# A change to a kernel

A Trainium2 kernel in raw Bass. Each change is traced through the code before it is run; then its result is given, and at the end why.

## The inputs

The reference program's inputs, by name, type and shape:

~~~text
L0_attn_x: float32 [1, 1024, 256]
L0_attn_wq: float32 [256, 256]
L0_attn_wk: float32 [256, 256]
L0_attn_wv: float32 [256, 256]
L0_attn_wo: float32 [256, 256]
L0_ffn_gate_weight: float32 [64, 256]
L0_ffn_w_gate: float32 [64, 256, 96]
L0_ffn_w_up: float32 [64, 256, 96]
L0_ffn_w_down: float32 [64, 96, 256]
~~~

## The kernel

This version passes the check below. Parts that the changes do not touch are left out, as marked.

~~~python
from contextlib import ExitStack
import concourse.bass as bass
from concourse import mybir
F32 = mybir.dt.float32
F32R = mybir.dt.float32r
BF16 = mybir.dt.bfloat16
I32 = mybir.dt.int32
U32 = mybir.dt.uint32
ALU = mybir.AluOpType
ACT = mybir.ActivationFunctionType
AX = mybir.AxisListType
P = 128
N = 1024
D = 256
NT = N // P
DC = D // P
H = 16
DK = D // H
HG = 4
G = H // HG
VW = 32
E = 64
K = 8
I = 96
ROW = D + 1 + 2 * K
TOK, EXP, WGT = D, D + 1, D + 1 + K
MASKED = -1.0e30
TAKEN = -3.0e38
EPS = 1e-5
LN_FIRST = 2
PAIRS = N * K
U = 4
STEPS = (PAIRS // P + E) // U
TILES = STEPS * U + 4
NY = U
A_BANKS = (6, 7)
STAGE_DMAS = 5
A_STEPS = ((0, 1), (2,), (3,), (4,), (5,), (6,), (7,), ())
def a_units(i):
    width = (i + 1) * P
    return [(0, width)] if width <= 512 else [(0, 512), (512, width - 512)]
def halves(kt):
    return [(max(kt * P, lo), lo + 512) for lo in (0, 512) if kt * P < lo + 512]
def build(nc, x, cos, sin, w_in, w_out, w_gu, w_down, out):
    ctx = ExitStack()
    with ctx:
        def sb(name, shape, dt=F32):
            return ctx.enter_context(nc.sbuf_tensor(name, shape, dt))
        def sem(name):
            return ctx.enter_context(nc.semaphore(name))
        def dram(name, shape, dt=F32):
            return nc.dram_tensor(name, shape, dt).ap()
        WIN = 3 * D + E
        qk_parts = dram("qk_parts", [2, 2 * D, N])
        slots = dram("slots", [PAIRS + P, ROW])
# ... lines 56 to 60 left out
        w_in_sb = sb("w_in_sb", [P, DC, WIN])
# ... lines 62 to 77 left out
        rope_c = sb("rope_c", [P, 2, 2 * D])
# ... lines 79 to 82 left out
        v_aug = sb("v_aug", [P, NT, H, VW])
# ... lines 84 to 89 left out
        probs = sb("probs", [P, 2, HG, N])
# ... lines 91 to 110 left out
        n_i = sb("n_i", [P, 2, E], I32)
        n_e = sb("n_e", [P, E])
        t_end = sb("t_end", [P, E])
# ... lines 114 to 119 left out
        spread = sb("spread", [P, 3, P])
        tile_row = sb("tile_row", [1, 2, TILES], I32)
        tile_exp = sb("tile_exp", [P, TILES])
        tile_out = sb("tile_out", [P, TILES])
        steps_f = sb("steps_f", [P, 1], I32)
        steps_i = sb("steps_i", [P, 1], I32)
        def part_of(flat, n, width, rows_=P):
            return flat[0:rows_, n * width:(n + 1) * width]
        w_in_flat = w_in_sb[:, :, :].rearrange("p c n -> p (c n)")
        rope_c_flat = rope_c[:, :, :].rearrange("p b n -> p (b n)")
        rope_s_flat = rope_s[:, :, :].rearrange("p b n -> p (b n)")
        qk_rot_flat = qk_rot[:, :, :].rearrange("p b n -> p (b n)")
        hidden_sb = sb("hh", [I, 2 * P])
        xg = [sb(f"xg{u}", [P, ROW]) for u in range(U)]
        wgu = [part_of(w_in_flat, u, DC * 2 * I).rearrange("p (c i) -> p c i", c=DC) for u in range(U)]
        wdn = [part_of(rope_c_flat, u, D, I) for u in range(U)]
        y_sb = [part_of(rope_s_flat, u, D) for u in range(U)]
        xgT = [part_of(qk_rot_flat, u, D) for u in range(2)]
        th = [part_of(qk_rot_flat, 4 + u, P, I) for u in range(2)]
        sg = [part_of(qk_rot_flat, 6 + u, P, I) for u in range(2)]
        hh = [part_of(hidden_sb, u, P, I) for u in range(2)]
        w_junk = [sb(f"w_junk{u}", [P, K]) for u in range(U)]
        w_slot = [sb(f"w_slot{u}", [P, 1]) for u in range(U)]
        dst = [sb(f"dst{u}", [P, 1], I32) for u in range(U)]
        ps = ctx.enter_context(nc.psum_tensor("ps", [P, 8, 512], F32))
        s_x = [sem(f"x_loaded{t}") for t in range(NT)]
        s_w = sem("weights_loaded")
# ... lines 147 to 174 left out
        s_pv = sem("pv_done")
# ... lines 176 to 193 left out
        s_xg = [sem(f"tile_rows{u}") for u in range(U)]
        s_wt = [sem(f"tile_weights{u}") for u in range(U)]
        s_T = sem("tile_transposed")
        s_Te = sem("tile_xT_ready")
        s_gu = sem("tile_gate_up")
        s_th = sem("tile_tanh")
        s_sg = sem("tile_silu")
        s_h = sem("tile_hidden")
        s_dn = sem("tile_down")
        s_meta = sem("tile_destinations")
        s_y = sem("tile_result")
        s_add = [sem(f"tile_added{u}") for u in range(U)]
        s_yl = [sem(f"sums_loaded{j}") for j in range(NY)]
        s_yp = sem("partial_sum")
        s_turn = sem("tile_may_be_added")
        s_all = sem("all_added")
        s_fin = [sem(f"final_sum{i}") for i in range(2)]
        s_out = sem("stored")
        CONSTS = 8
# ... lines 213 to 223 left out
        def b_no(g, kt, j):
            return (g * NT + kt) * HG + j
        def sum_buf(j):
            return probs[:, j // 2, 2 * (j % 2):2 * (j % 2) + 2, :].rearrange("p a (t d) -> p (a t) d", d=D)
        block = ctx.enter_context(nc.Block())
        @block.sync
        def _(sp):
# ... lines 231 to 239 left out
            for j in range(NY):
                for r in range(0, N + P, 3 * P):
                    sp.dma_start(y_acc[j][r:r + 3 * P, :].rearrange("(p a) d -> p (a d)", a=3),
                                 zero[:, :]).then_inc(s_zeroed, 16)
            sp.dma_start(slots[PAIRS:PAIRS + P, :], zero[:, 0:ROW]).then_inc(s_zeroed, 16)
            for t in range(NT):
                for w, (tile, ready) in enumerate(((part_hi, s_hi), (part_lo, s_lo))):
# ... lines 247 to 250 left out
            def stage(g):
                if g >= 2:
                    sp.wait_ge(s_bp, b_no(g - 2, NT - 1, HG - 1) + 1)
                for j in range(HG):
                    f = (g * HG + j) * DK
                    q, k = qk_parts[:, f:f + DK, :], qk_parts[:, D + f:D + f + DK, :]
                    qd, kd = qz[:, g % 2, j, :].bitcast(F32), kz[:, g % 2, j, :].bitcast(F32)
                    for dst_rows, src in ((qd[0:32], q), (qd[32:64], q), (kd[0:32], k),
                                          (kd[32:48], k[1]), (kd[48:64], k[0])):
                        sp.dma_start(dst_rows, src).then_inc(s_staged[g % 2], 16)
            def place_negmax(g):
                sp.wait_ge(s_neg, g + 1)
                if g < 2:
                    sp.wait_ge(s_clear, 16 * 8)
                for r, src in ((96, neg_hi), (97, neg_lo)):
                    sp.dma_start(qz[r:r + 1, g % 2, :, :].bitcast(F32).rearrange("o h (i q) -> o (h i) q", q=P),
                                 src[:, g % 2, :].bitcast(F32)).then_inc(s_negd[g % 2], 16)
# ... lines 268 to 272 left out
            for g in range(1, G):
                place_negmax(g)
                if g + 1 < G:
                    stage(g + 1)
            sp.wait_ge(s_zeroed, 16 * (3 * NY + 1))
            sp.wait_ge(s_res, NT)
            sp.dma_start(y_acc[0][0:N, :].rearrange("(t p) d -> p t d", p=P), x_sb[:, :, :]).then_inc(s_resd, 16)
            sp.wait_ge(s_table, 1)
            sp.wait_ge(s_scat, 16 * NT * K)
            count = sp.value_load(steps_i[0:1, 0:1], min_val=0, max_val=STEPS)
            def load(n, u, reuse):
                first = sp.value_load(tile_row[0:1, 0, bass.ds(n, 1)], min_val=0, max_val=PAIRS)
                expert = sp.value_load(tile_row[0:1, 1, bass.ds(n, 1)], min_val=0, max_val=E - 1)
                if reuse is not None:
                    sp.wait_ge(s_T, reuse + 1)
                    sp.wait_ge(s_meta, reuse + 1)
                sp.dma_start(xg[u][:, :], slots[bass.ds(first, P), :]).then_inc(s_xg[u], 16)
                if reuse is not None:
                    sp.wait_ge(s_dn, reuse + 1)
                sp.dma_start(wgu[u][:, :, :].rearrange("p c i -> p (c i)"),
                             w_gu[bass.ds(expert, 1), :, :].rearrange("a p i -> (a p) i")).then_inc(s_wt[u], 16)
                sp.dma_start(wdn[u][:, :],
                             w_down[bass.ds(expert, 1), :, :].rearrange("a p i -> (a p) i")).then_inc(s_wt[u], 16)
            load(0, 0, None)
            load(1, 1, None)
            load(2, 2, None)
            load(3, 3, None)
            with sp.Fori(0, STEPS) as s:
                with sp.If(s < count):
                    for u in range(U):
                        load(s * U + U + u, u, s * U + u)
            for j in range(NY):
                sp.wait_ge(s_all, 1)
                sp.dma_start(sum_buf(j), y_acc[j][0:N, :].rearrange("(t p) d -> p t d", p=P)).then_inc(s_yl[j], 16)
            sp.wait_ge(s_fin[0], 1)
# ... lines 308 to 313 left out
        def _(pool):
            chained = [0]
            def link(ins):
                chained[0] += 1
                ins.then_inc(s_pchain, 1)
                pool.wait_ge(s_pchain, chained[0])
# ... lines 320 to 342 left out
            pool.iota(part[:, :], [[N, 2]], base=0, channel_multiplier=1,
                      allow_small_or_imprecise_dtypes=True).then_inc(s_const, 1)
            link(pool.memset(v_aug[:, :, :, DK:VW], 0.0))
            pool.memset(v_aug[:, :, :, DK:DK + 1], 1.0).then_inc(s_const, 1)
            for t in range(NT):
                pool.wait_ge(s_rope, 3 * (t + 1))
                if t >= 2:
                    pool.wait_ge(s_qkT, t - 1)
                pool.tensor_tensor(qk_rot[:, t % 2, :], rope_c[:, t % 2, :], rope_s[:, t % 2, :],
                                   ALU.add).then_inc(s_rot, 1)
            pool.wait_ge(s_route, 1)
            pool.wait_ge(s_sloti, 1)
            for t in range(NT):
                for k in range(K):
                    pool.indirect_dma_start(slots[:, :], bass.IndirectOffsetOnAxis(ap=slot_i[:, t, k:k + 1], axis=0),
                                            rows[:, t, :], None).then_inc(s_scat, 16)
            pool.wait_ge(s_resd, 16)
            pool.wait_ge(s_zeroed, 16 * (3 * NY + 1))
            def add(n, u, before):
                pool.wait_ge(s_y, n + 1)
                if before is not None:
                    pool.wait_ge(s_add[u], 16 * before)
                pool.sem_inc(s_turn, 1)
                pool.indirect_dma_start(y_acc[u][:, :], bass.IndirectOffsetOnAxis(ap=dst[u][:, 0:1], axis=0),
                                        y_sb[u][:, :], None, compute_op=ALU.add).then_inc(s_add[u], 16)
            count = pool.value_load(steps_i[0:1, 0:1], min_val=0, max_val=STEPS)
            add(0, 0, None)
            with pool.Fori(0, STEPS) as s:
                with pool.If(s < count):
                    for u in range(1, U + 1):
                        add(s * U + u, u % U, s if u < U else s + 1)
            pool.wait_ge(s_add[0], count * 16 + 16)
            for u in range(1, U):
                pool.wait_ge(s_add[u], count * 16)
            pool.sem_inc(s_all, 1)
            for j in range(NY):
                pool.wait_ge(s_yl[j], 16)
            h = slice(NT // 2, NT)
            link(pool.tensor_tensor(sum_buf(2)[:, h], sum_buf(2)[:, h], sum_buf(3)[:, h], ALU.add))
            pool.drain().then_inc(s_yp, 1)
        @block.scalar
        def _(act):
            act.dma_start(cos_sb[:, :, :], cos).then_inc(s_w, 16)
            act.dma_start(sin_sb[:, :, :], sin).then_inc(s_w, 16)
            act.dma_start(w_in_sb[:, :, :], w_in.rearrange("(c p) n -> p c n", p=P)).then_inc(s_w, 16)
            act.dma_start(w_out_sb[:, :, :], w_out.rearrange("(c p) n -> p c n", p=P)).then_inc(s_w, 16)
            def xT_out(t):
                act.wait_ge(s_xT, t + 1)
                act.activation(xnT[:, :, t * P:(t + 1) * P],
                               ps[:, t % 2, 0:DC * P].rearrange("p (c n) -> p c n", n=P), ACT.Copy).then_inc(s_xTe, 1)
            def v_out(t):
                act.wait_ge(s_proj, t + 1)
                act.activation(v_aug[:, t, :, 0:DK], ps[:, 4 + t % 2, 0:D].rearrange("p (h c) -> p h c", c=DK), ACT.Copy)
                act.activation(logits[:, t, :], ps[:, 4 + t % 2, D:D + E], ACT.Copy).then_inc(s_vlog, 1)
            def hi_out(t):
                act.wait_ge(s_qkT, t + 1)
                if t >= 2:
                    act.wait_ge(s_parts[t % 2], 32 * (t // 2))
                act.activation(part_hi[:, t % 2, :], ps[:, 6 + t % 2, :], ACT.Copy).then_inc(s_hi, 1)
            xT_out(0)
            for t in range(NT):
# ... lines 404 to 409 left out
            def exps(g, kt, j):
                n = b_no(g, kt, j)
                act.wait_ge(s_bp, n + 1)
                if kt * HG + j >= 2 * HG or g > 0:
                    act.wait_ge(s_pv, g * NT + kt - 1)
                act.activation(probs[:, kt % 2, j, kt * P:N],
                               ps[:, 2 * (n % 2):2 * (n % 2) + 2, :].rearrange("p a b -> p (a b)")[:, kt * P:N],
                               ACT.Exp, scale=DK ** -0.5).then_inc(s_be, 1)
            def att_out(g):
                act.wait_ge(s_pv, (g + 1) * NT)
                if g >= 1:
                    act.wait_ge(s_ap, a_no[("post", g - 1, 1)] + 1)
                act.activation(att_raw[:, :], ps[:, 4:6, :].rearrange("p a b -> p (a b)"), ACT.Copy).then_inc(s_acc, 1)
            for g in range(G):
                for kt in range(NT):
# ... lines 425 to 432 left out
            for t in range(NT):
                act.wait_ge(s_aT, t + 1)
                act.activation(attT[:, :, t * P:(t + 1) * P],
                               ps[:, t % 2, 0:DC * P].rearrange("p (c n) -> p c n", n=P), ACT.Copy).then_inc(s_aTe, 1)
            act.wait_ge(s_table, 1)
            count = act.value_load(steps_i[0:1, 0:1], min_val=0, max_val=STEPS)
            def tanh(n, b, reuse):
                act.wait_ge(s_gu, n + 1)
                if reuse:
                    act.wait_ge(s_h, n - 1)
                act.activation(th[b][:, :], ps[0:I, 2 + b, 0:P], ACT.Tanh, scale=0.5).then_inc(s_th, 1)
            def result(n, u, b, added):
                act.wait_ge(s_dn, n + 1)
                act.wait_ge(s_meta, n + 1)
                if added is not None:
                    act.wait_ge(s_add[u], 16 * added)
                act.activation(y_sb[u][:, :], ps[:, 4 + b, 0:D], ACT.Copy, scale=w_slot[u][:, 0:1]).then_inc(s_y, 1)
            tanh(0, 0, False)
            with act.Fori(0, STEPS) as s:
                with act.If(s < count):
                    for u in range(1, U + 1):
                        n = s * U + u
                        tanh(n, u % 2, u >= 2)
                        result(n - 1, (u - 1) % U, (u - 1) % 2, s)
            result(count * U, 0, 0, count)
        @block.tensor
        def _(pe):
            def x_transpose(t):
                pe.wait_ge(s_xn, t + 1)
                if t >= 2:
                    pe.wait_ge(s_xTe, t - 1)
                for c in range(DC):
                    last = pe.transpose(ps[:, t % 2, c * P:(c + 1) * P], rows[:, t, c * P:(c + 1) * P], ident[:, :])
                last.then_inc(s_xT, 1)
            def project(t):
                pe.wait_ge(s_xTe, t + 1)
                if t >= 2:
                    pe.wait_ge(s_rope, 3 * (t - 1))
                    pe.wait_ge(s_vlog, t - 1)
                for bank, lo, hi in ((4, 2 * D, WIN), (2, 0, 2 * D)):
                    for c in range(DC):
                        last = pe.matmul(ps[:, bank + t % 2, 0:hi - lo], xnT[:, c, t * P:(t + 1) * P],
                                         w_in_sb[:, c, lo:hi], start=(c == 0), stop=(c == DC - 1))
                last.then_inc(s_proj, 1)
            def qk_transpose(t):
                pe.wait_ge(s_rot, t + 1)
                if t >= 2:
                    pe.wait_ge(s_lo, t - 1)
                for b in range(4):
                    last = pe.transpose(ps[:, 6 + t % 2, b * P:(b + 1) * P], qk_rot[:, t % 2, b * P:(b + 1) * P],
                                        ident[:, :])
                last.then_inc(s_qkT, 1)
# ... lines 485 to 505 left out
            def a_free(key):
                n = a_no[key]
                if n >= 2:
                    pe.wait_ge(s_ad, n - 1)
                elif n == 0:
                    pe.wait_ge(s_lo, NT)
                return ps[:, A_BANKS[n % 2], :]
            def max_scores(g, i, j):
                for u, (lo, width) in enumerate(a_units(i)):
                    bank = a_free(("max", g, i, j, u))
                    pe.matmul(bank[:, 0:width], qz[0:96, g % 2, j, i * P:(i + 1) * P],
                              kz[0:96, g % 2, j, lo:lo + width], start=True, stop=True).then_inc(s_ap, 1)
            def neg_transpose(g):
                key = ("neg", g)
                bank = a_free(key)
                pe.wait_ge(s_mx, g + 1)
                pe.transpose(bank[0:HG * NT, 0:P], mx[:, g % 2, :, :].rearrange("p h i -> p (h i)"),
                             ident[:, :]).then_inc(s_ap, 1)
# ... lines 524 to 538 left out
            def pv(g, kt):
                pe.wait_ge(s_be, b_no(g, kt, HG - 1) + 1)
                if kt == 0 and g >= 1:
                    pe.wait_ge(s_acc, g)
                for lo, hi in halves(kt):
                    for j in range(HG):
                        last = pe.matmul(ps[VW * j:VW * (j + 1), 4 + lo // 512, lo % 512:(hi - 1) % 512 + 1],
                                         v_aug[:, kt, g * HG + j, :], probs[:, kt % 2, j, lo:hi],
                                         start=(kt == 0), stop=True,
                                         skip_group_check=True)
                last.then_inc(s_pv, 1)
            def post(g, q):
                bank = a_free(("post", g, q))
                pe.wait_ge(s_acc, g + 1)
                for t in range(4):
                    last = pe.transpose(bank[:, t * P:(t + 1) * P], att_raw[:, (4 * q + t) * P:(4 * q + t + 1) * P],
                                        ident[:, :])
                last.then_inc(s_ap, 1)
# ... lines 557 to 582 left out
            pe.matmul(ps[:, 4, 0:3 * P], ones[:, :], spread[:, :, :].rearrange("p a b -> p (a b)"),
                      start=True, stop=True).then_inc(s_spread2, 1)
            pe.wait_ge(s_att, 2 * G)
            for t in range(NT + 1):
# ... lines 587 to 592 left out
                if t >= 1:
# ... lines 594 to 597 left out
                    for c in range(DC):
                        last = pe.matmul(ps[:, 2 + o % 2, 0:D], attT[:, c, o * P:(o + 1) * P], w_out_sb[:, c, :],
                                         start=(c == 0), stop=(c == DC - 1))
                    last.then_inc(s_op, 1)
            pe.wait_ge(s_aTe, NT)
            pe.wait_ge(s_res, NT)
            pe.wait_ge(s_table, 1)
            count = pe.value_load(steps_i[0:1, 0:1], min_val=0, max_val=STEPS)
            def transpose_rows(n, u, b, turn, reuse):
                pe.wait_ge(s_xg[u], 16 * turn + 16)
                if reuse:
                    pe.wait_ge(s_Te, n - 1)
                for c in range(DC):
                    last = pe.transpose(ps[:, b, c * P:(c + 1) * P], xg[u][:, c * P:(c + 1) * P], ident[:, :])
                last.then_inc(s_T, 1)
            def gate_up(n, u, b, turn, reuse):
                pe.wait_ge(s_Te, n + 1)
                pe.wait_ge(s_wt[u], 32 * turn + 32)
                if reuse:
                    pe.wait_ge(s_h, n - 1)
                for w in range(2):
                    for c in range(DC):
                        last = pe.matmul(ps[0:I, 2 + b, w * P:(w + 1) * P], wgu[u][:, c, w * I:(w + 1) * I],
                                         xgT[b][:, c * P:(c + 1) * P], start=(c == 0), stop=(c == DC - 1))
                last.then_inc(s_gu, 1)
            def down(n, u, b, reuse):
                pe.wait_ge(s_h, n + 1)
                if reuse:
                    pe.wait_ge(s_y, n - 1)
                pe.matmul(ps[:, 4 + b, 0:D], hh[b][:, :], wdn[u][:, :], start=True, stop=True).then_inc(s_dn, 1)
            transpose_rows(0, 0, 0, 0, False)
            gate_up(0, 0, 0, 0, False)
            transpose_rows(1, 1, 1, 0, False)
            with pe.Fori(0, STEPS) as s:
                with pe.If(s < count):
                    for u in range(1, U + 1):
                        n = s * U + u
                        gate_up(n, u % U, u % 2, s if u < U else s + 1, u >= 2)
                        down(n - 1, (u - 1) % U, (u - 1) % 2, u >= 3)
                        transpose_rows(n + 1, (u + 1) % U, (u + 1) % 2, s if u + 1 < U else s + 1, True)
            down(count * U, 0, 0, False)
        @block.vector
        def _(dve):
            chained = [0]
            def link(ins):
                chained[0] += 1
                ins.then_inc(s_vchain, 1)
                dve.wait_ge(s_vchain, chained[0])
            def measure(t):
                dve.wait_ge(s_x[t], 16)
                link(dve.bn_stats(stats[:, t, :], x_sb[:, t, :]))
                link(dve.bn_aggr(moments[:, t, :], stats[:, t, :]))
                dve.tensor_scalar(var_eps[:, t:t + 1], moments[:, t, 1:2], EPS, None, ALU.add).then_inc(s_var, 1)
            def normalise(t):
                dve.wait_ge(s_rstd, 1 if t < LN_FIRST else 2)
                dve.tensor_scalar(rows[:, t, 0:D], x_sb[:, t, :], moments[:, t, 0:1], rstd[:, t:t + 1],
                                  ALU.subtract, ALU.mult).then_inc(s_xn, 1)
            def rotate(t):
                dve.wait_ge(s_proj, t + 1)
# ... lines 657 to 660 left out
                def table(tab):
                    return tab[:, t, :].rearrange("p (a c) -> p a c", a=1).to_broadcast([P, heads, DK])
                dve.tensor_tensor(rope_c[:, t % 2, :].rearrange("p (h c) -> p h c", c=DK), qk, table(cos_sb),
                                  ALU.mult).then_inc(s_rope, 1)
                for odd in range(2):
                    dve.tensor_tensor(rope_s[:, t % 2, :].rearrange("p (h c) -> p h c", c=DK)[:, :, odd::2],
                                      qk[:, :, 1 - odd::2], table(sin_sb)[:, :, odd::2], ALU.mult).then_inc(s_rope, 1)
            def lo_out(t):
                dve.wait_ge(s_hi, t + 1)
                if t >= 2:
                    dve.wait_ge(s_parts[t % 2], 32 * (t // 2))
                dve.tensor_tensor(part_lo[:, t % 2, :], ps[:, 6 + t % 2, :], part_hi[:, t % 2, :].bitcast(F32),
                                  ALU.subtract).then_inc(s_lo, 1)
# ... lines 674 to 695 left out
            link(last)
            dve.tensor_scalar(chosen[:, :, :], replaced[:, :, :], TAKEN, None, ALU.is_equal).then_inc(s_chosen, 1)
            dve.tensor_tensor(top_d[:, :, :], top_v[:, :, :], top_v[:, :, 0:1].to_broadcast([P, NT, K]),
                              ALU.subtract).then_inc(s_d, 1)
            dve.tensor_copy(rows[:, :, EXP:EXP + K], top_i[:, :, :])
            link(dve.tensor_copy(rows[:, :, TOK:TOK + 1], tok_i[:, :].rearrange("p (t a) -> p t a", a=1)))
            def count_and_map():
# ... lines 703 to 713 left out
                link(last)
                dve.tensor_scalar(slot_i[:, :, :], slot_f[:, :, :], -1.0, None, ALU.add).then_inc(s_sloti, 1)
            def weights():
                dve.wait_ge(s_e, 1)
                link(dve.tensor_reduce(top_s[:, :], top_e[:, :, :], AX.X, ALU.add))
                link(dve.reciprocal(top_r[:, :], top_s[:, :]))
                dve.scalar_tensor_tensor(rows[:, :, WGT:WGT + K], top_e[:, :, :], 0.5,
                                         top_r[:, :].rearrange("p (t a) -> p t a", a=1).to_broadcast([P, NT, K]),
                                         ALU.mult, ALU.mult).then_inc(s_route, 1)
            def tile_columns():
                link(dve.tensor_scalar(n_i[:, 0, :], cnt[:, :], float(P - 1), None, ALU.add))
                link(dve.tensor_scalar(n_i[:, 1, :], n_i[:, 0, :], 7, None, ALU.arith_shift_right))
                link(dve.tensor_scalar(n_e[:, :], n_i[:, 1, :], 1.0, None, ALU.max))
                link(dve.tensor_tensor_scan(t_end[:, :], ones[:, 0:E], n_e[:, :], 0.0, ALU.mult, ALU.add))
                dve.tensor_scalar(steps_f[:, :], t_end[:, E - 1:E], 2.0, None, ALU.add)
                link(dve.tensor_tensor(t_beg[:, :], t_end[:, :], n_e[:, :], ALU.subtract))
                dve.tensor_scalar(steps_i[:, :], steps_f[:, :], 2, None, ALU.arith_shift_right)
                dve.scalar_tensor_tensor(shift_e[:, :], t_beg[:, :], -float(P), base_e[:, :], ALU.mult, ALU.add)
                dve.tensor_scalar(is_le[:, 0, :], t_beg[:, :], part[:, 0:1], None, ALU.is_le)
                link(dve.tensor_scalar(is_le[:, 1, :], t_end[:, :], part[:, 0:1], None, ALU.is_le))
                dve.tensor_reduce(col[:, 0:1], is_le[:, 1, :], AX.X, ALU.add)
                link(dve.tensor_tensor(hot[:, :], is_le[:, 0, :], is_le[:, 1, :], ALU.subtract))
                dve.tensor_tensor_reduce(junk_e[:, 0, :], hot[:, :], shift_e[:, :], 1.0, 0.0, ALU.mult, ALU.add,
                                         col[:, 1:2])
                link(dve.tensor_tensor_reduce(junk_e[:, 1, :], hot[:, :], end_e[:, :], 1.0, 0.0, ALU.mult, ALU.add,
                                              col[:, 2:3]))
                dve.tensor_scalar(col[:, 3:4], col[:, 0:1], float(E - 1), None, ALU.min)
                link(dve.scalar_tensor_tensor(col[:, 4:5], part[:, 0:1], float(P), col[:, 1:2], ALU.mult, ALU.add))
                link(dve.tensor_scalar(col[:, 4:5], col[:, 4:5], float(PAIRS), None, ALU.min))
                link(dve.tensor_tensor(col[:, 5:6], col[:, 2:3], col[:, 4:5], ALU.subtract))
                for a, c in enumerate((4, 3, 5)):
                    last = dve.tensor_scalar(spread[:, a, :], ident[:, :], col[:, c:c + 1], None, ALU.mult)
                last.then_inc(s_spread, 1)
            def tables():
                link(dve.memset(tile_row[:, 0, :], PAIRS))
                dve.memset(tile_row[:, 1, :], 0)
                dve.memset(tile_exp[:, :], 0.0)
                link(dve.tensor_copy(tile_out[:, :], part[:, 1:2].to_broadcast([P, TILES])))
                dve.wait_ge(s_spread2, 1)
                dve.tensor_copy(tile_row[0:1, 0, 0:P], ps[0:1, 4, 0:P])
                dve.tensor_copy(tile_row[0:1, 1, 0:P], ps[0:1, 4, P:2 * P])
                dve.tensor_copy(tile_exp[:, 0:P], ps[:, 4, P:2 * P])
                dve.tensor_scalar(tile_out[:, 0:P], ps[:, 4, 2 * P:3 * P], part[:, 0:1], part[:, 1:2],
                                  ALU.is_le, ALU.mult).then_inc(s_table, 1)
            def use_max(g, i, j):
                for u, (lo, width) in enumerate(a_units(i)):
                    n = a_no[("max", g, i, j, u)]
                    bank = ps[:, A_BANKS[n % 2], 0:width]
                    dve.wait_ge(s_ap, n + 1)
                    if lo + width == (i + 1) * P:
                        dve.tensor_tensor_reduce(bank, bank, mask_qk[:, 512 - width:512], 1.0, TAKEN,
                                                 ALU.add, ALU.max, mx[:, g % 2, j, i:i + 1]).then_inc(s_ad, 1)
                    else:
                        dve.reduce_max(mx_low[:, g % 2, j, i - 4:i - 3], bank, AX.X).then_inc(s_ad, 1)
            def use_neg(g):
                dve.wait_ge(s_ad, a_no[("neg", g)])
                dve.tensor_tensor(mx[:, g % 2, :, 4:8], mx[:, g % 2, :, 4:8], mx_low[:, g % 2, :, :],
                                  ALU.max).then_inc(s_mx, 1)
                n = a_no[("neg", g)]
                dve.wait_ge(s_ap, n + 1)
                bank = ps[0:HG * NT, A_BANKS[n % 2], 0:P]
                link(dve.tensor_scalar(neg_hi[:, g % 2, :], bank, -1.0, None, ALU.mult))
                dve.scalar_tensor_tensor(neg_lo[:, g % 2, :], bank, -1.0, neg_hi[:, g % 2, :].bitcast(F32),
                                         ALU.mult, ALU.subtract).then_inc(s_neg, 1)
                dve.wait_ge(s_neg, g + 1)
                dve.sem_inc(s_ad, 1)
            def use_post(g, q):
                n = a_no[("post", g, q)]
                dve.wait_ge(s_ap, n + 1)
                bank = ps[:, A_BANKS[n % 2], :].rearrange("p (t h c) -> p t h c", h=HG, c=VW)
                link(dve.reciprocal(rec[:, :, :].rearrange("p t (h a) -> p t h a", a=1), bank[:, :, :, DK:DK + 1]))
                dve.tensor_tensor(
                    att[:, 4 * q:4 * q + 4, g * HG * DK:(g + 1) * HG * DK].rearrange("p t (h c) -> p t h c", c=DK),
                    bank[:, :, :, 0:DK],
                    rec[:, :, :].rearrange("p t (h a) -> p t h a", a=1).to_broadcast([P, 4, HG, DK]),
                    ALU.mult).then_inc(s_att, 1)
                dve.wait_ge(s_att, 2 * g + q + 1)
                dve.sem_inc(s_ad, 1)
# ... lines 792 to 809 left out
            for t in range(NT):
                dve.wait_ge(s_op, t + 1)
                dve.tensor_tensor(x_sb[:, t, :], ps[:, 2 + t % 2, 0:D], x_sb[:, t, :], ALU.add).then_inc(s_res, 1)
            dve.wait_ge(s_table, 1)
            count = dve.value_load(steps_i[0:1, 0:1], min_val=0, max_val=STEPS)
            def meta(n, u, turn, added):
                dve.wait_ge(s_xg[u], 16 * turn + 16)
                if added is not None:
                    dve.wait_ge(s_add[u], 16 * added)
                dve.scalar_tensor_tensor(w_junk[u][:, :], xg[u][:, EXP:EXP + K], tile_exp[:, bass.ds(n, 1)],
                                         xg[u][:, WGT:WGT + K], ALU.is_equal, ALU.mult, accum_out=w_slot[u][:, 0:1])
                dve.tensor_tensor(dst[u][:, 0:1], xg[u][:, TOK:TOK + 1], tile_out[:, bass.ds(n, 1)],
                                  ALU.max).then_inc(s_meta, 1)
            def rows_out(n, b, reuse):
                dve.wait_ge(s_T, n + 1)
                if reuse:
                    dve.wait_ge(s_gu, n - 1)
                dve.tensor_copy(xgT[b][:, :], ps[:, b, 0:DC * P]).then_inc(s_Te, 1)
            def hidden(n, b, reuse):
                dve.wait_ge(s_th, n + 1)
                dve.scalar_tensor_tensor(sg[b][:, :], th[b][:, :], 1.0, ps[0:I, 2 + b, 0:P],
                                         ALU.add, ALU.mult).then_inc(s_sg, 1)
                dve.wait_ge(s_sg, n + 1)
                if reuse:
                    dve.wait_ge(s_dn, n - 1)
                dve.tensor_tensor(hh[b][:, :], sg[b][:, :], ps[0:I, 2 + b, P:2 * P], ALU.mult).then_inc(s_h, 1)
            rows_out(0, 0, False)
            rows_out(1, 1, False)
            hidden(0, 0, False)
            meta(0, 0, 0, None)
            with dve.Fori(0, STEPS) as s:
                with dve.If(s < count):
                    for u in range(1, U + 1):
                        n = s * U + u
                        rows_out(n + 1, (u + 1) % 2, True)
                        hidden(n, u % 2, u >= 2)
                        meta(n, u % U, s if u < U else s + 1, s if u < U else s + 1)
            for j in range(NY):
                dve.wait_ge(s_yl[j], 16)
            a, b = slice(0, NT // 2), slice(NT // 2, NT)
            link(dve.tensor_tensor(sum_buf(0)[:, a], sum_buf(0)[:, a], sum_buf(1)[:, a], ALU.add))
            link(dve.tensor_tensor(sum_buf(0)[:, a], sum_buf(0)[:, a], sum_buf(2)[:, a], ALU.add))
            dve.tensor_tensor(sum_buf(0)[:, a], sum_buf(0)[:, a], sum_buf(3)[:, a], ALU.add).then_inc(s_fin[0], 1)
            link(dve.tensor_tensor(sum_buf(0)[:, b], sum_buf(0)[:, b], sum_buf(1)[:, b], ALU.add))
            dve.wait_ge(s_yp, 1)
            dve.tensor_tensor(sum_buf(0)[:, b], sum_buf(0)[:, b], sum_buf(2)[:, b], ALU.add).then_inc(s_fin[1], 1)
def kernel(**inputs):
    import numpy as np
# ... lines 858 to 862 left out
    cos = np.repeat(np.cos(ang), 2, axis=1).astype(f32)
    sin = np.repeat(np.sin(ang), 2, axis=1).astype(f32) * np.tile(np.array([-1, 1], f32), DK // 2)
    def by_tile(a):
        return np.ascontiguousarray(a.reshape(NT, P, DK).transpose(1, 0, 2))
    a = {k: np.asarray(v) for k, v in inputs.items()}
    w_in = np.concatenate([a["L0_attn_wq"].T, a["L0_attn_wk"].T, a["L0_attn_wv"].T, a["L0_ffn_gate_weight"].T], 1)
    gu = np.concatenate([a["L0_ffn_w_gate"], a["L0_ffn_w_up"]], 2)
    gu = gu.reshape(E, DC, P, 2 * I).transpose(0, 2, 1, 3).reshape(E, P, DC * 2 * I)
    arrays = {
        "x": a["L0_attn_x"].reshape(N, D), "cos": by_tile(cos), "sin": by_tile(sin), "w_in": w_in,
        "w_out": a["L0_attn_wo"].T, "w_gu": gu, "w_down": a["L0_ffn_w_down"],
    }
    arrays = {k: np.ascontiguousarray(v) for k, v in arrays.items()}
    nc = bacc.Bacc("TRN2", target_bir_lowering=False, num_devices=1)
    args = [nc.dram_tensor(k, v.shape, mybir.dt.from_np(v.dtype), kind="ExternalInput").ap() for k, v in arrays.items()]
    out = nc.dram_tensor("out", (N, D), F32, kind="ExternalOutput").ap()
    build(nc, *args, out)
    r = run_bass_kernel_spmd(nc, [arrays], core_ids=[0])
    return r.results[0]["out"].reshape(1, N, D)
~~~

## The check

Each version is built for the chip and then run in the instruction-level simulator with its race detector on. The run must end, and the outputs must be finite and agree with the reference within bounds. A version can fail by a data race, a semaphore race, a deadlock, NaN or inf, wrong values, a read of memory that it has not written, or a refusal by the build. The simulator fills memory that was never written with NaN and refuses most reads of bytes that still belong to an earlier tile. The race detector takes semaphore waits and drains, with what follows from them, as order. Queue order serves between TensorE's matmuls and transposes, except in the row-tile case below; on another engine it does not order a compute instruction's write after an earlier compute instruction's read, whatever the distance. It also counts as data races, when nothing orders them, two engines on one PSUM bank and 32-partition quadrant, reads included; two matmuls from different row tiles of one tiling mode into one bank and quadrant; and two Pool instructions in which different Q7 cores both read or both write the same 16 partitions, the cores being counted from each operand's start partition. A wait on an engine's compute instruction covers its earlier compute instructions. Most reads of SBUF or PSUM bytes last written under another tensor's name are refused, padding included.

## Change 1, to the kernel above

~~~diff
--- before.py
+++ after.py
@@ -24,15 +24,17 @@
 I = 96
 ROW = D + 1 + 2 * K
 TOK, EXP, WGT = D, D + 1, D + 1 + K
+W_ROW = DC * 2 * I + D
 MASKED = -1.0e30
 TAKEN = -3.0e38
 EPS = 1e-5
 LN_FIRST = 2
 PAIRS = N * K
-U = 4
+U = 8
 STEPS = (PAIRS // P + E) // U
-TILES = STEPS * U + 4
-NY = U
+MIN_STEPS = E // U
+TILES = STEPS * U + U
+NY = 4
 A_BANKS = (6, 7)
 STAGE_DMAS = 5
 A_STEPS = ((0, 1), (2,), (3,), (4,), (5,), (6,), (7,), ())
@@ -41,7 +43,10 @@
     return [(0, width)] if width <= 512 else [(0, 512), (512, width - 512)]
 def halves(kt):
     return [(max(kt * P, lo), lo + 512) for lo in (0, 512) if kt * P < lo + 512]
-def build(nc, x, cos, sin, w_in, w_out, w_gu, w_down, out):
+def wait_turn(eng, semaphore, value):
+    if not isinstance(value, int) or value > 0:
+        eng.wait_ge(semaphore, value)
+def build(nc, x, cos, sin, w_in, w_out, w_exp, out):
     ctx = ExitStack()
     with ctx:
         def sb(name, shape, dt=F32):
@@ -125,22 +130,23 @@
         steps_i = sb("steps_i", [P, 1], I32)
         def part_of(flat, n, width, rows_=P):
             return flat[0:rows_, n * width:(n + 1) * width]
-        w_in_flat = w_in_sb[:, :, :].rearrange("p c n -> p (c n)")
-        rope_c_flat = rope_c[:, :, :].rearrange("p b n -> p (b n)")
+        v_flat = v_aug[:, :, :, :].rearrange("p t h c -> p (t h c)")
+        probs_flat = probs[:, :, :, :].rearrange("p b h n -> p (b h n)")
         rope_s_flat = rope_s[:, :, :].rearrange("p b n -> p (b n)")
         qk_rot_flat = qk_rot[:, :, :].rearrange("p b n -> p (b n)")
-        hidden_sb = sb("hh", [I, 2 * P])
-        xg = [sb(f"xg{u}", [P, ROW]) for u in range(U)]
-        wgu = [part_of(w_in_flat, u, DC * 2 * I).rearrange("p (c i) -> p c i", c=DC) for u in range(U)]
-        wdn = [part_of(rope_c_flat, u, D, I) for u in range(U)]
-        y_sb = [part_of(rope_s_flat, u, D) for u in range(U)]
+        xg = [part_of(v_flat, u, ROW) for u in range(U)]
+        w_all = [part_of(probs_flat, u, W_ROW) for u in range(U)]
+        wgu = [w[:, 0:DC * 2 * I].rearrange("p (c i) -> p c i", c=DC) for w in w_all]
+        wdn = [w[0:I, DC * 2 * I:W_ROW] for w in w_all]
+        y_sb = [part_of(rope_s_flat, u, D) for u in range(NY)]
         xgT = [part_of(qk_rot_flat, u, D) for u in range(2)]
         th = [part_of(qk_rot_flat, 4 + u, P, I) for u in range(2)]
         sg = [part_of(qk_rot_flat, 6 + u, P, I) for u in range(2)]
-        hh = [part_of(hidden_sb, u, P, I) for u in range(2)]
-        w_junk = [sb(f"w_junk{u}", [P, K]) for u in range(U)]
-        w_slot = [sb(f"w_slot{u}", [P, 1]) for u in range(U)]
-        dst = [sb(f"dst{u}", [P, 1], I32) for u in range(U)]
+        hidden_sb = sb("hidden_sb", [I, 2 * P])
+        hh = [hidden_sb[:, u * P:(u + 1) * P] for u in range(2)]
+        w_junk = [sb(f"w_junk{u}", [P, K]) for u in range(NY)]
+        w_slot = [sb(f"w_slot{u}", [P, 1]) for u in range(NY)]
+        dst = [sb(f"dst{u}", [P, 1], I32) for u in range(NY)]
         ps = ctx.enter_context(nc.psum_tensor("ps", [P, 8, 512], F32))
         s_x = [sem(f"x_loaded{t}") for t in range(NT)]
         s_w = sem("weights_loaded")
@@ -202,7 +208,7 @@
         s_dn = sem("tile_down")
         s_meta = sem("tile_destinations")
         s_y = sem("tile_result")
-        s_add = [sem(f"tile_added{u}") for u in range(U)]
+        s_add = [sem(f"tile_added{u}") for u in range(NY)]
         s_yl = [sem(f"sums_loaded{j}") for j in range(NY)]
         s_yp = sem("partial_sum")
         s_turn = sem("tile_may_be_added")
@@ -279,28 +285,27 @@
             sp.dma_start(y_acc[0][0:N, :].rearrange("(t p) d -> p t d", p=P), x_sb[:, :, :]).then_inc(s_resd, 16)
             sp.wait_ge(s_table, 1)
             sp.wait_ge(s_scat, 16 * NT * K)
-            count = sp.value_load(steps_i[0:1, 0:1], min_val=0, max_val=STEPS)
-            def load(n, u, reuse):
+            sp.wait_ge(s_pv, G * NT)
+            count = sp.value_load(steps_i[0:1, 0:1], min_val=MIN_STEPS, max_val=STEPS)
+            def load(n, u, last):
                 first = sp.value_load(tile_row[0:1, 0, bass.ds(n, 1)], min_val=0, max_val=PAIRS)
                 expert = sp.value_load(tile_row[0:1, 1, bass.ds(n, 1)], min_val=0, max_val=E - 1)
-                if reuse is not None:
-                    sp.wait_ge(s_T, reuse + 1)
-                    sp.wait_ge(s_meta, reuse + 1)
-                sp.dma_start(xg[u][:, :], slots[bass.ds(first, P), :]).then_inc(s_xg[u], 16)
-                if reuse is not None:
-                    sp.wait_ge(s_dn, reuse + 1)
-                sp.dma_start(wgu[u][:, :, :].rearrange("p c i -> p (c i)"),
-                             w_gu[bass.ds(expert, 1), :, :].rearrange("a p i -> (a p) i")).then_inc(s_wt[u], 16)
-                sp.dma_start(wdn[u][:, :],
-                             w_down[bass.ds(expert, 1), :, :].rearrange("a p i -> (a p) i")).then_inc(s_wt[u], 16)
-            load(0, 0, None)
-            load(1, 1, None)
-            load(2, 2, None)
-            load(3, 3, None)
+                if last is not None:
+                    sp.wait_ge(s_T, last + 1)
+                    sp.wait_ge(s_meta, last + 1)
+                sp.dma_start(xg[u], slots[bass.ds(first, P), :]).then_inc(s_xg[u], 16)
+                if last is not None:
+                    sp.wait_ge(s_dn, last + 1)
+                sp.dma_start(w_all[u], w_exp[bass.ds(expert, 1), :, :].rearrange("a p i -> (a p) i")).then_inc(s_wt[u], 16)
+            for u in range(U):
+                load(u, u, None)
             with sp.Fori(0, STEPS) as s:
                 with sp.If(s < count):
                     for u in range(U):
                         load(s * U + U + u, u, s * U + u)
+            for u in range(U):
+                sp.wait_ge(s_xg[u], count * 16 + 16)
+                sp.wait_ge(s_wt[u], count * 16 + 16)
             for j in range(NY):
                 sp.wait_ge(s_all, 1)
                 sp.dma_start(sum_buf(j), y_acc[j][0:N, :].rearrange("(t p) d -> p t d", p=P)).then_inc(s_yl[j], 16)
@@ -360,20 +365,22 @@
             pool.wait_ge(s_zeroed, 16 * (3 * NY + 1))
             def add(n, u, before):
                 pool.wait_ge(s_y, n + 1)
-                if before is not None:
-                    pool.wait_ge(s_add[u], 16 * before)
+                wait_turn(pool, s_add[u], 16 * before)
                 pool.sem_inc(s_turn, 1)
                 pool.indirect_dma_start(y_acc[u][:, :], bass.IndirectOffsetOnAxis(ap=dst[u][:, 0:1], axis=0),
-                                        y_sb[u][:, :], None, compute_op=ALU.add).then_inc(s_add[u], 16)
-            count = pool.value_load(steps_i[0:1, 0:1], min_val=0, max_val=STEPS)
-            add(0, 0, None)
-            with pool.Fori(0, STEPS) as s:
+                                        y_sb[u], None, compute_op=ALU.add).then_inc(s_add[u], 16)
+            count = pool.value_load(steps_i[0:1, 0:1], min_val=MIN_STEPS, max_val=STEPS)
+            def step(s):
+                for u in range(1, U + 1):
+                    add(s * U + u, u % NY, s * (U // NY) + u // NY)
+            add(0, 0, 0)
+            step(0)
+            with pool.Fori(1, STEPS) as s:
                 with pool.If(s < count):
-                    for u in range(1, U + 1):
-                        add(s * U + u, u % U, s if u < U else s + 1)
-            pool.wait_ge(s_add[0], count * 16 + 16)
-            for u in range(1, U):
-                pool.wait_ge(s_add[u], count * 16)
+                    step(s)
+            pool.wait_ge(s_add[0], count * (16 * U // NY) + 16)
+            for u in range(1, NY):
+                pool.wait_ge(s_add[u], count * (16 * U // NY))
             pool.sem_inc(s_all, 1)
             for j in range(NY):
                 pool.wait_ge(s_yl[j], 16)
@@ -435,26 +442,27 @@
                 act.activation(attT[:, :, t * P:(t + 1) * P],
                                ps[:, t % 2, 0:DC * P].rearrange("p (c n) -> p c n", n=P), ACT.Copy).then_inc(s_aTe, 1)
             act.wait_ge(s_table, 1)
-            count = act.value_load(steps_i[0:1, 0:1], min_val=0, max_val=STEPS)
-            def tanh(n, b, reuse):
+            count = act.value_load(steps_i[0:1, 0:1], min_val=MIN_STEPS, max_val=STEPS)
+            def tanh(n, b):
                 act.wait_ge(s_gu, n + 1)
-                if reuse:
-                    act.wait_ge(s_h, n - 1)
-                act.activation(th[b][:, :], ps[0:I, 2 + b, 0:P], ACT.Tanh, scale=0.5).then_inc(s_th, 1)
+                wait_turn(act, s_h, n - 1)
+                act.activation(th[b], ps[0:I, 2 + b, 0:P], ACT.Tanh, scale=0.5).then_inc(s_th, 1)
             def result(n, u, b, added):
                 act.wait_ge(s_dn, n + 1)
                 act.wait_ge(s_meta, n + 1)
-                if added is not None:
-                    act.wait_ge(s_add[u], 16 * added)
-                act.activation(y_sb[u][:, :], ps[:, 4 + b, 0:D], ACT.Copy, scale=w_slot[u][:, 0:1]).then_inc(s_y, 1)
-            tanh(0, 0, False)
-            with act.Fori(0, STEPS) as s:
+                wait_turn(act, s_add[u], 16 * added)
+                act.activation(y_sb[u], ps[:, 4 + b, 0:D], ACT.Copy, scale=w_slot[u][:, 0:1]).then_inc(s_y, 1)
+            def step(s):
+                for u in range(1, U + 1):
+                    n = s * U + u
+                    tanh(n, u % 2)
+                    result(n - 1, (u - 1) % NY, (u - 1) % 2, s * (U // NY) + (u - 1) // NY)
+            tanh(0, 0)
+            step(0)
+            with act.Fori(1, STEPS) as s:
                 with act.If(s < count):
-                    for u in range(1, U + 1):
-                        n = s * U + u
-                        tanh(n, u % 2, u >= 2)
-                        result(n - 1, (u - 1) % U, (u - 1) % 2, s)
-            result(count * U, 0, 0, count)
+                    step(s)
+            result(count * U, 0, 0, count * (U // NY))
         @block.tensor
         def _(pe):
             def x_transpose(t):
@@ -602,40 +610,41 @@
             pe.wait_ge(s_aTe, NT)
             pe.wait_ge(s_res, NT)
             pe.wait_ge(s_table, 1)
-            count = pe.value_load(steps_i[0:1, 0:1], min_val=0, max_val=STEPS)
-            def transpose_rows(n, u, b, turn, reuse):
+            count = pe.value_load(steps_i[0:1, 0:1], min_val=MIN_STEPS, max_val=STEPS)
+            def transpose_rows(n, u, b, turn):
                 pe.wait_ge(s_xg[u], 16 * turn + 16)
-                if reuse:
-                    pe.wait_ge(s_Te, n - 1)
+                wait_turn(pe, s_Te, n - 1)
                 for c in range(DC):
                     last = pe.transpose(ps[:, b, c * P:(c + 1) * P], xg[u][:, c * P:(c + 1) * P], ident[:, :])
                 last.then_inc(s_T, 1)
-            def gate_up(n, u, b, turn, reuse):
+            def gate_up(n, u, b, turn):
                 pe.wait_ge(s_Te, n + 1)
-                pe.wait_ge(s_wt[u], 32 * turn + 32)
-                if reuse:
-                    pe.wait_ge(s_h, n - 1)
+                pe.wait_ge(s_wt[u], 16 * turn + 16)
+                wait_turn(pe, s_h, n - 1)
                 for w in range(2):
                     for c in range(DC):
                         last = pe.matmul(ps[0:I, 2 + b, w * P:(w + 1) * P], wgu[u][:, c, w * I:(w + 1) * I],
                                          xgT[b][:, c * P:(c + 1) * P], start=(c == 0), stop=(c == DC - 1))
                 last.then_inc(s_gu, 1)
-            def down(n, u, b, reuse):
+            def down(n, u, b):
                 pe.wait_ge(s_h, n + 1)
-                if reuse:
-                    pe.wait_ge(s_y, n - 1)
-                pe.matmul(ps[:, 4 + b, 0:D], hh[b][:, :], wdn[u][:, :], start=True, stop=True).then_inc(s_dn, 1)
-            transpose_rows(0, 0, 0, 0, False)
-            gate_up(0, 0, 0, 0, False)
-            transpose_rows(1, 1, 1, 0, False)
-            with pe.Fori(0, STEPS) as s:
+                pe.matmul(ps[:, 4 + b, 0:D], hh[b], wdn[u], start=True, stop=True).then_inc(s_dn, 1)
+            def step(s):
+                for u in range(1, U + 1):
+                    n = s * U + u
+                    gate_up(n, u % U, u % 2, s + u // U)
+                    transpose_rows(n + 2, (u + 2) % U, u % 2, s + (u + 2) // U)
+                    down(n - 1, (u - 1) % U, (u - 1) % 2)
+                    wait_turn(pe, s_y, n - 1)
+            transpose_rows(0, 0, 0, 0)
+            transpose_rows(1, 1, 1, 0)
+            gate_up(0, 0, 0, 0)
+            transpose_rows(2, 2, 0, 0)
+            step(0)
+            with pe.Fori(1, STEPS) as s:
                 with pe.If(s < count):
-                    for u in range(1, U + 1):
-                        n = s * U + u
-                        gate_up(n, u % U, u % 2, s if u < U else s + 1, u >= 2)
-                        down(n - 1, (u - 1) % U, (u - 1) % 2, u >= 3)
-                        transpose_rows(n + 1, (u + 1) % U, (u + 1) % 2, s if u + 1 < U else s + 1, True)
-            down(count * U, 0, 0, False)
+                    step(s)
+            down(count * U, 0, 0)
         @block.vector
         def _(dve):
             chained = [0]
@@ -722,12 +731,12 @@
                                          ALU.mult, ALU.mult).then_inc(s_route, 1)
             def tile_columns():
                 link(dve.tensor_scalar(n_i[:, 0, :], cnt[:, :], float(P - 1), None, ALU.add))
-                link(dve.tensor_scalar(n_i[:, 1, :], n_i[:, 0, :], 7, None, ALU.arith_shift_right))
+                link(dve.tensor_scalar(n_i[:, 1, :], n_i[:, 0, :], P.bit_length() - 1, None, ALU.arith_shift_right))
                 link(dve.tensor_scalar(n_e[:, :], n_i[:, 1, :], 1.0, None, ALU.max))
                 link(dve.tensor_tensor_scan(t_end[:, :], ones[:, 0:E], n_e[:, :], 0.0, ALU.mult, ALU.add))
-                dve.tensor_scalar(steps_f[:, :], t_end[:, E - 1:E], 2.0, None, ALU.add)
+                dve.tensor_scalar(steps_f[:, :], t_end[:, E - 1:E], float(U - 2), None, ALU.add)
                 link(dve.tensor_tensor(t_beg[:, :], t_end[:, :], n_e[:, :], ALU.subtract))
-                dve.tensor_scalar(steps_i[:, :], steps_f[:, :], 2, None, ALU.arith_shift_right)
+                dve.tensor_scalar(steps_i[:, :], steps_f[:, :], U.bit_length() - 1, None, ALU.arith_shift_right)
                 dve.scalar_tensor_tensor(shift_e[:, :], t_beg[:, :], -float(P), base_e[:, :], ALU.mult, ALU.add)
                 dve.tensor_scalar(is_le[:, 0, :], t_beg[:, :], part[:, 0:1], None, ALU.is_le)
                 link(dve.tensor_scalar(is_le[:, 1, :], t_end[:, :], part[:, 0:1], None, ALU.is_le))
@@ -811,39 +820,40 @@
                 dve.wait_ge(s_op, t + 1)
                 dve.tensor_tensor(x_sb[:, t, :], ps[:, 2 + t % 2, 0:D], x_sb[:, t, :], ALU.add).then_inc(s_res, 1)
             dve.wait_ge(s_table, 1)
-            count = dve.value_load(steps_i[0:1, 0:1], min_val=0, max_val=STEPS)
-            def meta(n, u, turn, added):
+            count = dve.value_load(steps_i[0:1, 0:1], min_val=MIN_STEPS, max_val=STEPS)
+            def meta(n, u, y, turn, added):
                 dve.wait_ge(s_xg[u], 16 * turn + 16)
-                if added is not None:
-                    dve.wait_ge(s_add[u], 16 * added)
-                dve.scalar_tensor_tensor(w_junk[u][:, :], xg[u][:, EXP:EXP + K], tile_exp[:, bass.ds(n, 1)],
-                                         xg[u][:, WGT:WGT + K], ALU.is_equal, ALU.mult, accum_out=w_slot[u][:, 0:1])
-                dve.tensor_tensor(dst[u][:, 0:1], xg[u][:, TOK:TOK + 1], tile_out[:, bass.ds(n, 1)],
+                wait_turn(dve, s_add[y], 16 * added)
+                dve.scalar_tensor_tensor(w_junk[y][:, :], xg[u][:, EXP:EXP + K], tile_exp[:, bass.ds(n, 1)],
+                                         xg[u][:, WGT:WGT + K], ALU.is_equal, ALU.mult, accum_out=w_slot[y][:, 0:1])
+                dve.tensor_tensor(dst[y][:, 0:1], xg[u][:, TOK:TOK + 1], tile_out[:, bass.ds(n, 1)],
                                   ALU.max).then_inc(s_meta, 1)
-            def rows_out(n, b, reuse):
+            def rows_out(n, b):
                 dve.wait_ge(s_T, n + 1)
-                if reuse:
-                    dve.wait_ge(s_gu, n - 1)
-                dve.tensor_copy(xgT[b][:, :], ps[:, b, 0:DC * P]).then_inc(s_Te, 1)
-            def hidden(n, b, reuse):
+                wait_turn(dve, s_gu, n - 1)
+                dve.tensor_copy(xgT[b], ps[:, b, 0:DC * P]).then_inc(s_Te, 1)
+            def hidden(n, b):
                 dve.wait_ge(s_th, n + 1)
-                dve.scalar_tensor_tensor(sg[b][:, :], th[b][:, :], 1.0, ps[0:I, 2 + b, 0:P],
+                dve.scalar_tensor_tensor(sg[b], th[b], 1.0, ps[0:I, 2 + b, 0:P],
                                          ALU.add, ALU.mult).then_inc(s_sg, 1)
                 dve.wait_ge(s_sg, n + 1)
-                if reuse:
-                    dve.wait_ge(s_dn, n - 1)
-                dve.tensor_tensor(hh[b][:, :], sg[b][:, :], ps[0:I, 2 + b, P:2 * P], ALU.mult).then_inc(s_h, 1)
-            rows_out(0, 0, False)
-            rows_out(1, 1, False)
-            hidden(0, 0, False)
-            meta(0, 0, 0, None)
-            with dve.Fori(0, STEPS) as s:
+                wait_turn(dve, s_dn, n - 1)
+                dve.tensor_tensor(hh[b], sg[b], ps[0:I, 2 + b, P:2 * P], ALU.mult).then_inc(s_h, 1)
+            def step(s):
+                for u in range(1, U + 1):
+                    n = s * U + u
+                    rows_out(n + 2, u % 2)
+                    hidden(n, u % 2)
+                    meta(n, u % U, u % NY, s + u // U, s * (U // NY) + u // NY)
+            rows_out(0, 0)
+            rows_out(1, 1)
+            hidden(0, 0)
+            meta(0, 0, 0, 0, 0)
+            rows_out(2, 0)
+            step(0)
+            with dve.Fori(1, STEPS) as s:
                 with dve.If(s < count):
-                    for u in range(1, U + 1):
-                        n = s * U + u
-                        rows_out(n + 1, (u + 1) % 2, True)
-                        hidden(n, u % 2, u >= 2)
-                        meta(n, u % U, s if u < U else s + 1, s if u < U else s + 1)
+                    step(s)
             for j in range(NY):
                 dve.wait_ge(s_yl[j], 16)
             a, b = slice(0, NT // 2), slice(NT // 2, NT)
@@ -868,9 +878,11 @@
     w_in = np.concatenate([a["L0_attn_wq"].T, a["L0_attn_wk"].T, a["L0_attn_wv"].T, a["L0_ffn_gate_weight"].T], 1)
     gu = np.concatenate([a["L0_ffn_w_gate"], a["L0_ffn_w_up"]], 2)
     gu = gu.reshape(E, DC, P, 2 * I).transpose(0, 2, 1, 3).reshape(E, P, DC * 2 * I)
+    down = np.pad(a["L0_ffn_w_down"], ((0, 0), (0, P - I), (0, 0)))
+    w_exp = np.concatenate([gu, down], 2)
     arrays = {
         "x": a["L0_attn_x"].reshape(N, D), "cos": by_tile(cos), "sin": by_tile(sin), "w_in": w_in,
-        "w_out": a["L0_attn_wo"].T, "w_gu": gu, "w_down": a["L0_ffn_w_down"],
+        "w_out": a["L0_attn_wo"].T, "w_exp": w_exp,
     }
     arrays = {k: np.ascontiguousarray(v) for k, v in arrays.items()}
     nc = bacc.Bacc("TRN2", target_bir_lowering=False, num_devices=1)
~~~

### Trace

1. The diff, in order.
- Constants: `W_ROW` = 640, `U` = 8, `STEPS` = 128/8 = 16, `MIN_STEPS` = 8, `TILES` = 136, `NY` = 4 as before.
- `wait_turn` skips integer waits of 0 or less. `build` takes `w_exp`.
- Buffers: `xg` moves into `v_aug`, weights into `probs`. `hh` comes from a renamed `hidden_sb`. `y_sb`, `w_junk`, `w_slot`, `dst` and `s_add` number `NY`.
- SP: a wait on `s_pv`, one weight DMA per tile, eight prologue loads, final waits on `s_xg` and `s_wt`.
- Pool, ACT, PE, DVE: step 0 peeled, loop from 1. PE and DVE run `transpose_rows` and `rows_out` two tiles ahead. PE waits `s_y` after `down`.
- DVE tile count: `U - 2`, shift 3. Host: `w_exp` joined and padded.

2. Sizes. `xg`: 8 × 273 = 2184 of `v_aug`'s 8 × 16 × 32 = 4096 columns. `w_all`: 8 × 640 = 5120 of 2 × 4 × 1024 = 8192. `y_sb`: 4 × 256 = 1024, exactly `rope_s`. Four separate `xg` tensors vanish, while the tile tables gain four columns, so space shrinks. All views keep their tensor's own name.

3. Can the first loads overwrite live attention data? `sp.wait_ge(s_pv, G * NT)` waits for 32, one per `pv(g, kt)`, the last matmul of each. The Trainium skill states that matmuls complete in program order, so every `pv` read of `probs` and `v_aug` is finished. The exps' writes to `probs` come before, since `pv` waits on `s_be`, and `v_out` precedes those exps on ACT. Pool's memsets of `v_aug` come before too, since PE waits `s_const` ≥ `CONSTS` before the first `pv`. Afterwards `attT`, a view of `probs`, is still written by ACT and read by the output projection, which SP's earlier `sp.wait_ge(s_res, NT)` covers; otherwise nothing printed reads either tensor except the new views and `sum_buf`.

4. Tile count. Work covers tiles 0 to 8·count. With T = 64, (64 + 6) >> 3 = 8, 65 tiles. T = 65 gives 8, 65 tiles; T = 66 gives 9, 73 tiles. Since `n_e` is at least 1, T ≥ 64 and `MIN_STEPS` = 8 holds, so the peeled step 0 is always wanted. T ≤ 128 gives at most 16. The last load index is 15·8 + 8 + 7 = 135, inside `TILES` = 136. Columns beyond 127 have `memset` values: row `PAIRS`, expert 0.

5. Ring slots and turns. In `transpose_rows(n + 2, (u + 2) % U, u % 2, s + (u + 2) // U)`, u = 1 in step 0 gives tile 3, slot 3, bank 1, turn 0; u = 6 gives tile 8, slot 0, turn 1; u = 8 gives tile 10, slot 2, turn 1. `gate_up` at u = 8 takes tile 8, slot 0, turn 1, waiting `s_wt[0]` ≥ 32: one DMA per load now adds 16, so that is the second load. `meta` at u = 8 waits `s_xg[0]` ≥ 32. The reload of a slot waits `s_T`, `s_meta` and `s_dn` at last + 1, covering transpose, DVE reads, and both matmul reads. The next DMA's increments therefore cannot fill an earlier wait; the skill warns of exactly that mixture for two DMAs in flight.

6. Does looking two tiles ahead spoil a bank or `xgT`? `transpose_rows(n + 2)` waits `s_Te` ≥ n + 1, so `rows_out(n)` has left bank n % 2. `rows_out(n + 2)` waits `s_gu` ≥ n + 1, so `gate_up(n)` has read `xgT[n % 2]`. In the prologue, tile 2 waits `s_Te` ≥ 1, then `s_gu` ≥ 1. Tiles 0 and 1 skip non-positive waits, and banks 0 and 1 were released by `s_aTe` ≥ NT.

7. Does `down`, having lost its own `s_y` wait, write a bank ACT still reads? Tile m needs `result(m - 2)`, meaning `s_y` ≥ m − 1. Iteration n issues `down(n - 1)`, needing n − 2; iteration n − 1 ended with exactly `s_y` ≥ n − 2. For n = 3, iteration 2 waited for 1. The trailing `down(count * U)` needs 8·count − 1, and the last iteration waited for that. The moved wait serves the next call.

8. Remaining DVE/ACT buffers. `gate_up(n)` and `tanh(n)` wait `s_h` ≥ n − 1, freeing bank 2 + b and `th[b]`. The write of `sg[b]` after its read two tiles earlier is not left to queue order: `hidden(n)` waits `s_th`, and `tanh(n)` waited `s_h`. `hh[b]` waits `s_dn` ≥ n − 1. Two engines do not read bank 2 + b together, as `hidden` follows `s_th`.

9. Four-deep result ring. Tile m has index m % 4 and m // 4 earlier adds there. `result` at u = 8, s = 0: m = 7, index 3, added (8 − 1)//4 = 1. `add` and `meta` at u = 8: tile 8, index 0, count 2. Step 1, u = 5: tile 13, index 1, count 2 + 1 = 3. Each wait equals all increments possible by then, because `add(m)` needs `s_y`, which needs `meta(m)`. Thus `dst`, `w_slot`, `w_junk` and `y_sb` are free on reuse, and accumulates into one `y_acc` remain serial. The skill requires such a wait between accumulating DMAs.

10. Can the engines wait in a circle? At iteration n, PE does `gate_up(n)` (needs `hidden(n - 2)`), the transpose of n + 2 (`rows_out(n)`, and the row load of n + 2, which needs the transpose and `meta` of n − 6 and, through SP's queue, `down(n - 7)`), then `down(n - 1)`, then waits for `result(n - 2)`. That result needs `down(n - 2)`, `meta(n - 2)` and `add(n - 6)`, all earlier. ACT reaches `tanh(n)` after `result(n - 2)`. DVE's `rows_out(n + 2)` precedes `hidden(n)`, but its transpose needs only the earlier `rows_out(n)`. `meta(n)` needs `add(n - 4)`. Every edge leads to an earlier point. In the prologue `rows_out(2)` needs transpose 2, issued before `down(0)`.

11. End. Index 0 receives 2·count + 1 adds: Pool waits 32·count + 16 there, 32·count elsewhere. SP waits `s_xg` and `s_wt` at 16·count + 16, which is count + 1 loads, so the unused final loads have landed. Without that, weight DMAs into `probs` would meet `sum_buf` loads; the printed waits close it. PE's reads of `w_all` end before `s_all` through `s_dn`, `s_y` and the adds.

12. Operands. `w_exp` is [64, 128, 640]; `wdn` takes rows 0 to 95, columns 384 to 639, and `hh[b]` is [96, 128], so contraction starts and lengths agree. `arrays` is ordered as `build`'s arguments. Left-out lines such as `count_and_map` are not judged.

13. The riskiest access is the weight DMA into `probs`, closed at the start by `sp.wait_ge(s_res, NT)` and at the end by `sp.wait_ge(s_wt[u], count * 16 + 16)`. Second is `down` without its own wait, closed by the preceding iteration's `wait_turn(pe, s_y, n - 1)`. No fault survives, so the forecast is a pass, with residual doubt in unseen lines.

Verdict before the run: it passes the check (chance of passing: 88 in 100).

### Result

The version passed the check.

## Why change 1 passed

A near version failed with a data race:

~~~text
RaceCondition: Single-core race (core 0)
WRITE(probs) without proper synchronization with prior op WRITE(probs) that updates tile_weights2 to 208, but this WRITE only waited on tile_weights2 >= 192. Both are SDMA packets (numbered per (queue, engine) ring, over the whole run, in the order their producers registered them): prior is packets on HWDGE queue of SP (qSPDynamicHW) engines 0,1,2,3,4,5,6,7,8,9,10,11,12,13,14,15 (#331 on engine 0); current is packets on HWDGE queue of SP (qSPDynamicHW) engines 0,1,2,3,4,5,6,7,8,9,10,11,12,13,14,15 (#342 on engine 0): same ring (engine 0), but no packet from #331 up to (not including) #342 carr [cut]
[cut]
~~~

From that version to this one:

~~~diff
--- before.py
+++ after.py
@@ -304,4 +304,7 @@
                     for u in range(U):
                         load(s * U + U + u, u, s * U + u)
+            for u in range(U):
+                sp.wait_ge(s_xg[u], count * 16 + 16)
+                sp.wait_ge(s_wt[u], count * 16 + 16)
             for j in range(NY):
                 sp.wait_ge(s_all, 1)
~~~

The weak spot is the move of the expert weights into `probs`, which `sum_buf(j)` also uses for the final sums. The loop loads tiles ahead: each slot gets `count` + 1 weight loads. The last tile computed is `count * U`, in slot 0. The final weight loads of slots 1 to 7 are never consumed by a matmul, so no `gate_up` waits for them, and `s_all`, which follows the adds of tiles up to `count * U`, waits on none of their increments.

Of the added lines, `sp.wait_ge(s_wt[u], count * 16 + 16)` closes this before the `sum_buf` loads are issued; `sp.wait_ge(s_xg[u], count * 16 + 16)` covers the row loads into `v_aug`, which `sum_buf` does not touch. In the near version both are absent. Its message shows a write of `probs` that raises `tile_weights2` to 208 = 13 × 16, while the later write had seen only 192 = 12 × 16; so `count` was 12 and the thirteenth load was open. Slot 2 holds columns 1280 to 1919, inside `sum_buf(0)`'s 0 to 2047; the later write is likely that load, since the message does not name it.

Both were issued by SP on one queue, and so share a ring on each engine. The deciding rule is the Trainium skill's, and the message agrees: descriptors of one queue may finish their writes out of order, and only the full semaphore count shows that data has landed. The start is held by `sp.wait_ge(s_res, NT)`.

On a chip. No chip run of this version is shown, and a pass in the simulator leaves that open.

The trace in hindsight. Step 11 decided it: it saw that the unused final loads would meet the `sum_buf` loads and named the waits that close this. The near run confirms exactly that hazard.

One slip, harmless: step 10 says of the transpose for `rows_out(n + 2)` that it "needs only the earlier `rows_out(n)`"; `transpose_rows` also waits on `s_xg[u]`, a load the same step names earlier.

The pass settles, for the simulator, the open doubt over unseen lines and the freedom from deadlock argued in step 10.

To carry over. When a prefetch ring is moved into a buffer that a later phase reuses, count the loads issued per slot against those a consumer waits for, and check that the surplus is awaited in full before the reuse; one shared DMA queue does not order the writes.
